# A change to a kernel

A Trainium2 kernel in raw Bass. Each change is traced through the code before it is run; then its result is given, and at the end why.

## The inputs

From the reference program:

~~~python
kernel_name = 'mk_conv_preact_d4_conv_nhwc128_r2_9071e2'
~~~

The reference program's inputs, by name, type and shape:

~~~text
x: float32 [16, 48, 48, 64]
L0_conv_Wf: float32 [64, 132]
L0_conv_bf: float32 [132]
L0_conv_k0: float32 [3, 3, 1, 64]
L0_conv_k1: float32 [5, 5, 1, 64]
L0_conv_k2: float32 [7, 7, 1, 64]
L0_conv_Wh: float32 [64, 64]
L0_conv_bh: float32 [64]
L0_conv_gamma: float32 [64]
L0_conv_beta: float32 [64]
L0_conv_Wp: float32 [64, 64]
L0_conv_bp: float32 [64]
L1_conv_ln_w: float32 [64]
L1_conv_ln_b: float32 [64]
L1_conv_w1: float32 [512, 64]
L1_conv_w2: float32 [64, 256]
L2_conv_A_kernel: float32 [64, 7, 7]
L2_conv_B_kernel: float32 [64, 7, 7]
L2_conv_gate_A_kernel: float32 [64, 7, 7]
L2_conv_gate_B_kernel: float32 [64, 7, 7]
L2_conv_W_out: float32 [64, 64]
L2_conv_b_out: float32 [64]
L3_conv_kernel: float32 [3, 3, 64, 64]
L3_conv_bias: float32 [64]
L3_conv_offset_w: float32 [3, 3, 64, 18]
L3_conv_offset_b: float32 [18]
~~~

## The kernel

This version passes the check below. Parts that the changes do not touch are left out, as marked.

~~~python
import concourse.bass as bass
from concourse import mybir
from collections import namedtuple
from contextlib import ExitStack
FP32 = mybir.dt.float32
BF16 = mybir.dt.bfloat16
I32 = mybir.dt.int32
U32 = mybir.dt.uint32
ALU = mybir.AluOpType
ACT = mybir.ActivationFunctionType
AX = mybir.AxisListType
B, H, W, C = 16, 48, 48, 64
# ... lines 13 to 16 left out
J = HW // 128
# ... lines 18 to 24 left out
ORG0 = tuple(m - 2 * PITCH * r for m, r in zip(MID0, RD0))
# ... lines 26 to 37 left out
NI = 4
NGRP = B // NI
RW = NR + 6
R0 = 2
KK = 9
# ... lines 43 to 48 left out
        self.eng, self.sem, self.base, self.n = eng, sem, 0, 0
    def start(self, base):
        self.base, self.n = base, 0
# ... lines 52 to 112 left out
def phase_prep(nc, T):
    I = T.ins
    with ExitStack() as ctx:
# ... lines 116 to 140 left out
        parts = sb("parts", [128, 3, 2, C], BF16)
# ... lines 142 to 234 left out
        def _(dve):
# ... lines 236 to 274 left out
            for k in range(3):
                link(v.tensor_copy(parts[:, k, :, :], wb))
                if k < 2:
                    link(v.tensor_tensor(wb, wb, parts[:, k, :, :], ALU.subtract))
            link(v.tensor_copy(hm[:, :, 0, :], parts[:, 0, :, :]))
            link(v.tensor_copy(hm[:, :, 1, :], parts[:, 1, :, :]))
            for a in range(2):
                link(v.tensor_copy(hw[:, 0:2, a, :], wab[:, :, :]))
                link(v.tensor_copy(hw[:, 2:4, a, :], parts[:, 2, :, :]))
# ... lines 284 to 332 left out
class GroupNorm:
# ... lines 334 to 346 left out
    def use(self, G, stage, m):
        return G * self.USES + stage * NI + m
    def of(self, P, offset, m):
        return P.G * self.USES + 2 * NI + 2 * P.first + offset + m
# ... lines 351 to 389 left out
def pair_dma(nc, eng, tile, dram, n, sem, load):
    for h, part in enumerate(halves(tile)):
        side = dram[bass.ds(n, 1), h, :, :, :].rearrange("a w r c -> (a w) r c")
        with nc.allow_non_contiguous_dma(reason="256-byte rows"):
            eng.dma_start(part, side).then_inc(sem, 16) if load else eng.dma_start(side, part).then_inc(sem, 16)
def bank(t, np_, shape):
# ... lines 396 to 399 left out
    sizes = dict(zip("abc", shape))
# ... lines 401 to 413 left out
class Stages:
    COUNT = 6
    def __init__(self, nc, ctx):
        self.sem = sems(nc, ctx, "stage").stage
# ... lines 418 to 421 left out
class StageA:
# ... lines 423 to 440 left out
    def load(self, sp, G, m):
        S = self.S
        pair_dma(self.nc, sp, self.xs[:, m % 2, :, :], self.xd, G * NI + m, (S.a_x_in0, S.a_x_in1)[m % 2], True)
    def first(self, sp, G):
# ... lines 445 to 447 left out
        self.load(sp, G, 0)
        self.load(sp, G, 1)
    def sp(self, sp, G, k, copied):
# ... lines 451 to 458 left out
        if k == 0:
            self.st.enter(sp, G, 0)
            if G == 0:
                self.first(sp, 0)
# ... lines 463 to 466 left out
        if 1 <= k <= 2:
            sp.wait_ge(S.a_used, NI * G + k)
            self.load(sp, G, k + 1)
        if k >= 2:
            store(k - 2)
        if k == 3:
            self.after.first(sp, G)
# ... lines 474 to 477 left out
    def act(self, act, G, k, between):
        nc, T, S, gn = self.nc, self.T, self.S, self.gn
        x_in, q_out = (S.a_x_in0, S.a_x_in1), (S.a_q_out0, S.a_q_out1)
# ... lines 481 to 484 left out
        if k < NI and p == 0:
            act.wait_ge(x_in[k % 2], 80 * G + 16 + 32 * (k // 2 + 1))
            gn.act_square(act, self.xs[:, k % 2, :, :], self.sq[:, :, :], gn.use(G, 0, k))
            if k == 0:
                between()
        if 1 <= k <= NI and p == 0:
            for g in range(6):
# ... lines 492 to 494 left out
                if g == 0:
                    between()
        if k < NI and p == 1:
            gn.act_std(act, PP, gn.use(G, 0, k))
        if k > NI or (k == 0 and p):
            between()
        if 1 <= k <= NI and p:
            if m >= 2 and p == 1:
                act.wait_ge(q_out[m % 2], 64 * G + 32)
            for g in (0, 1) if p == 1 else (2, 3):
# ... lines 505 to 508 left out
                if g % 2 == 0:
                    between()
# ... lines 511 to 544 left out
    def dve(self, dve, link, G, k):
        nc, T, S, gn, v = self.nc, self.T, self.S, self.gn, self.nc.vector
        x_in = (S.a_x_in0, S.a_x_in1)
# ... lines 548 to 555 left out
        if k < NI and p == 0:
            dve.wait_ge(x_in[k % 2], 80 * G + 16 + 32 * (k // 2 + 1))
# ... lines 558 to 573 left out
class StageB:
# ... lines 575 to 592 left out
    def load(self, sp, l, q):
        T = self.T
        for hi in range(2):
            src = bass.AP(T.zlw.tensor, T.zlw.offset + ORG0[l] - PITCH * hi + 4 * q * W * ZL0,
                          [[ZL0 - 1, W], [W * ZL0, 4], [1, LB[l]]])
            dst = halves(self.tt[:, q % 2, OB[l]:OB[l] + 4 * LB[l]])[hi].rearrange("p (c t) -> p c t", c=4)
            sp.dma_start(dst, src).then_inc(self.t_in[l][q % 2], 16)
    def first(self, sp, G):
# ... lines 601 to 603 left out
        for q in range(2):
            for l in range(3):
                self.load(sp, l, q)
    def sp(self, sp, G, k):
# ... lines 608 to 610 left out
        for l in range(3):
            q = k + 1 - l
            if 2 <= q < 16:
                sp.wait_ge(self.full[l], 16 * G + q - 1)
                self.load(sp, l, q)
        if k == 16:
            self.after.first(sp, G)
# ... lines 618 to 653 left out
    def act(self, act, G, k, between):
# ... lines 655 to 673 left out
        between()
# ... lines 675 to 707 left out
class StageC:
# ... lines 709 to 734 left out
        base = 0 if k == 0 else per + 2 * per * (k - 1)
# ... lines 736 to 739 left out
    def load_x(self, sp, G, m):
        S = self.S
        pair_dma(self.nc, sp, self.xs[:, m % 2, :, :], self.xd, G * NI + m, (S.c_x_in0, S.c_x_in1)[m % 2], True)
    def first(self, sp, G):
# ... lines 744 to 747 left out
        for u in range(2):
            self.load_q(sp, G, u)
            self.load_x(sp, G, u)
    def sp(self, sp, G, k):
# ... lines 752 to 761 left out
        if k >= 2:
# ... lines 763 to 765 left out
            if m < 2:
                sp.wait_ge(out[m % 2], 64 * G + 32)
                sp.wait_ge(self.gn.S.gn_reduced, self.gn.use(G, 1, m) + 1)
                self.load_x(sp, G, m + 2)
        if k == 4:
            self.after.load(sp, G, 0)
            self.after.load(sp, G, 1)
        if k == 5:
            for u in range(2):
                sp.wait_ge(out[u], 64 * (G + 1))
            self.after.load(sp, G, 2)
# ... lines 777 to 822 left out
    def act(self, act, G, k, between):
# ... lines 824 to 827 left out
        if not (1 <= k <= NI and p == 0 or k < NI and p == 1):
            between()
        if 1 <= k <= NI and p == 0:
            t2 = self.turns(k, True, 6)
            for g in range(6):
                act.wait_ge(S.c_t_full, 48 * G + t2 + g + 1)
                nc.scalar.activation(self.xt[:, 4 * g:4 * g + 4, :], self.pst[g % 2][0:C + 1, :, :], ACT.Copy).then_inc(S.c_t_free, 1)
                if g == 0:
                    between()
        u, t1 = k % 2, self.turns(k, False, 6)
        if k < NI and p == 1:
            act.wait_ge(S.c_gw, NI * G + k + 1)
            nc.scalar.activation(T.wh[C:C + 1, u, :], self.psw[C:C + 1, 0:C], ACT.Copy).then_inc(S.c_gwr, 1)
            between()
# ... lines 842 to 858 left out
    def dve(self, dve, link, G, k):
        nc, T, S, gn, v = self.nc, self.T, self.S, self.gn, self.nc.vector
        x_in, q_in = (S.c_x_in0, S.c_x_in1), (S.c_q_in0, S.c_q_in1)
# ... lines 862 to 864 left out
        if 1 <= k <= NI and p == 2:
            m, m2 = k - 1, self.turns(k, True, 3)
            u = m % 2
            dve.wait_ge(x_in[u], 80 * G + 16 + 32 * (m // 2 + 1))
# ... lines 869 to 906 left out
class StageL:
# ... lines 908 to 910 left out
    F = 4 * C
    def __init__(self, nc, ctx, tmp, T, st, gn, pb):
        def sb(name, shape, dt=FP32):
            return tmp.enter_context(nc.sbuf_tensor("l_" + name, shape, dt))
        F = self.F
# ... lines 916 to 939 left out
    def load(self, sp, G, m):
        with self.nc.allow_non_contiguous_dma(reason="256-byte rows"):
            src = self.sd[bass.ds(G * NI + m, 1), :, :, :].rearrange("a p j c -> (a p) j c")
            sp.dma_start(self.xs[:, m % 3, :, :], src).then_inc(self.lin[m % 3], 16)
    def loaded(self, eng, G, m):
        eng.wait_ge(self.lin[m % 3], 16 * (NI // 3 * (m // 3) + 1) + 16 * (2 if m % 3 == 0 else 1) * G)
    def sp(self, sp, G, k):
# ... lines 947 to 951 left out
        if k >= self.HEAD + self.PER and p == 2 or m == NI:
# ... lines 953 to 956 left out
            if m + 3 < NI:
                sp.wait_ge(out[m % 2], 32 * G + 16)
                self.load(sp, G, m + 3)
# ... lines 960 to 1026 left out
    def act(self, act, G, k, between):
# ... lines 1028 to 1056 left out
        if k == 0:
            self.st.enter(act, G, 3)
            between()
            square_h(0)
            std_h(0)
        if k == 1:
            layer_norm(0)
            h_out(0)
            between()
        m, p = divmod(k - self.HEAD, self.PER)
        if m == NI:
            between()
# ... lines 1069 to 1071 left out
        if p == 3 or p == 6 and not ahead:
            between()
        if p == 0:
            for j in range(J):
# ... lines 1076 to 1078 left out
                if j == 0:
                    between()
        if p == 1:
            between()
        if p == 2:
# ... lines 1084 to 1087 left out
            between()
# ... lines 1089 to 1092 left out
        if p == 4:
            upto(act, S.l_o_full, 3 * (NI * G + m))
            for q in range(3):
                g_out(m, q)
                if q == 0:
                    between()
        if p == 5:
            for q in range(3, 6):
                g_out(m, q)
                if q == 3:
                    between()
        if p == 6 and ahead:
            h_out(m + 1)
            between()
# ... lines 1107 to 1211 left out
class StageD:
# ... lines 1213 to 1215 left out
    def __init__(self, nc, ctx, tmp, T, st, gn, pb):
# ... lines 1217 to 1221 left out
        self.x_in, self.p_in = (S.n_in0, S.n_in1), (S.d_x0, S.d_x1)
        self.px = sb("px", [KP, 2, BR, BC_, C])
        self.wd = sb("wd", [KP, C, 3, WIN])
        self.gas = sb("gas", [WIN, C, 4])
        xs1 = sb("xs1", [NH, NR + 6, C])
        xs0 = sb("xs0", [NH, NR + 6, C])
        self.xs = [t[:, :, :] for t in (xs0, xs1)]
        self.xo = sb("xo", [NH, HC, 4, C])
        self.c1 = self.px[0:C, 0, 0, 0:6, :].rearrange("p b c -> p (b c)")
        self.sq, self.eg = T.spare, T.gate
        self.ab = T.spare.rearrange("p j c -> p (j c)").rearrange("p (c k) -> p c k", c=C)
        self.psx = [t.rearrange("p (c k) -> p c k", k=64) for t in (pb[0][0:NPAT, :], pb[1][0:NPAT, :])]
        self.pga = pb[2][0:WIN, 0:256].rearrange("p (c k) -> p c k", k=4)
        self.pgt = pb[2][0:C, 256:256 + 4 * WIN].rearrange("p (a b k) -> p a b k", a=2, b=2)
        self.psn = pb[4][:, 6 * C:8 * C]
    def sp(self, sp, P, k):
        nc, T, S = self.nc, self.T, self.S
        k, p = divmod(k, 4)
        if p:
            return
        def load_x(m):
            xs, d, sem = self.xs[m % 2], T.x2[P.base + m], self.x_in[m % 2]
            row = list(xs.ap[0])[0]
            for h, w0, n, x in ((0, 3, NR + 3, 0), (0, 0, 3, W - 3), (1, 0, NR + 3, NR - 3), (1, NR + 3, 3, 0)):
                dst = apv(xs, h * row + w0 * C, [[2 * row, H], [1, n * C]])
                sp.dma_start(dst, apv(d, x * C, [[W * C, H], [1, n * C]])).then_inc(sem, 16)
        def store(m):
            xo, d = self.xo[:, :, :, :], T.xh[P.first + m]
            row = list(xo.ap[0])[0]
            step = (YD * BC_ * C, HC * YD * BC_ * C)
            rows = [((ym - 3) % 4, 4, BR, ym, (ym + 1) // 4, 0) for ym in range(4)]
            rows += [(H - 3, 1, 3, 0, 0, 1), (0, 1, 1, 3, 12, 1), (1, 1, 2, 0, 13, 1)]
            for y, dy, n, ym, yd, across in rows:
                if not across:
                    yd = (y + 3) // 4
                for h in range(2):
                    src = apv(xo, (2 * y + h) * row, [[2 * dy * row, n], [4 * C, HC], [1, 4 * C]])
                    dst = apv(d, ym * step[1] + yd * BC_ * C + 4 * C * h, [[step[1] if across else BC_ * C, n], [step[0], HC], [1, 4 * C]])
                    sp.dma_start(dst, src).then_inc(S.n_out, 16)
        def patches(m):
            d = T.xh[P.first + m]
            step = YD * BC_ * C
            for r in (0, 4, 8):
                n = HC * min(4, HR - r)
                src = apv(d, r // 4 * BC_ * C, [[step, n], [1, NPAT * C]])
                sp.dma_start(self.px[HC * r:HC * r + n, m % 2, :, :, :].rearrange("p a b c -> p (a b c)"), src).then_inc(self.p_in[m % 2], 16)
        if k == 0:
# ... lines 1269 to 1275 stand in the diff
                    sp.wait_ge(S.n_out, 224 * (P.base + 1))
                    patches(0)
                if P.turn == 0:
                    src = apv(T.zl2, part * (C // 2) * 3 * ZL2, [[1, KP], [ZL2, 3 * C // 2], [1, WIN]])
                    sp.dma_start(dst.rearrange("p c s w -> p (c s) w"), src).then_inc((S.d_wd0, S.d_wd1)[part], 16)
                else:
                    n = C // 2 * 3 * WIN
                    sp.dma_start(dst.rearrange("p c s w -> p (c s w)"), T.wdx[:, part * n:part * n + n]).then_inc((S.d_wd0, S.d_wd1)[part], 16)
            if P.n > 2:
                load_x(2)
        if k < P.n:
            sp.wait_ge(S.n_done, P.base + k + 1)
            store(k)
        if 1 <= k < P.n:
            sp.wait_ge(S.n_out, 224 * (P.base + k + 1))
            if k >= 2:
                sp.wait_ge(S.d_conv, P.base + k - 1)
            patches(k)
            if k + 2 < P.n:
                load_x(k + 2)
        if P.turn == 0 and k == P.n:
            for sem in (S.d_wd0, S.d_wd1):
                sp.wait_ge(sem, 16)
            sp.dma_start(T.wdx, self.wd[:, :, :, :].rearrange("p c s w -> p (c s w)")).then_inc(S.d_kept, 16)
        if P.turn == 0 and k == P.n + 2:
            sp.wait_ge(S.d_kept, 16)
        if k == P.n + 2:
            self.st.leave(sp)
    def pe(self, pe, P, k):
        nc, T, S, gn = self.nc, self.T, self.S, self.gn
        k, p = divmod(k, 4)
        m, n = k - 2, k - 1
        px = self.px[:, m % 2, :, :, :].rearrange("p a b c -> p (a b) c")
        def conv(c):
            if m == 0 and c % 4 == 0:
                pe.wait_ge((S.d_wd0, S.d_wd1)[c // 4], 16 * (P.turn + 1))
            upto(pe, S.d_bt, 8 * (P.base + m) + c - 1)
            for i in range(8):
                ch = 8 * c + i
                rhs = apv(self.wd[:, ch, 0:2, :], 0, [list(self.wd[:, :, :, :].ap[0]), [WIN, 2], [HC, PR], [1, PC]])
                out = self.psx[c % 2][:, i, 0:2 * NPOS].rearrange("p (s a b) -> p s a b", s=2, a=PR)
                last = split_mm_32(nc, out, px[:, :, ch], rhs)
# ... lines 1318 to 1328 stand in the diff
                gn.pe_sum(pe, self.psn, NH, gn.of(P, 0, k))
        if 0 <= m < P.n and p == 3:
            if n >= 2:
                pe.wait_ge(S.d_gc, P.base + P.turn + n - 1)
            for ch in range(C):
                rhs = self.px[:, m % 2, 0:BR:BR - 1, 0:BC_:BC_ - 1, ch]
                last = nc.tensor.matmul(self.pga[:, ch, :].rearrange("p (a b) -> p a b", a=2), self.wd[:, ch, 2, :], rhs, start=True, stop=True)
            if n == 1:
                last.then_inc(S.d_ga, 1)
                pe.wait_ge(S.d_ga, P.base + P.turn + 1)
                pe.sem_inc(S.d_conv, 1)
        if n >= 2 and p == (0 if m == P.n else 3):
            if m == P.n:
                pe.wait_ge(S.d_gc, P.base + P.turn + n - 1)
            for s in range(4):
                last = nc.tensor.transpose(self.pgt[:, s // 2, s % 2, :], self.gas[:, :, s], T.ident[0:WIN, 0:WIN])
            last.then_inc(S.d_ga, 1)
            pe.wait_ge(S.d_ga, P.base + P.turn + n)
            if m < P.n:
                pe.sem_inc(S.d_conv, 1)
        if k == P.n + 2 and p == 0:
            self.st.leave(pe)
    def act(self, act, P, k, between):
        nc, T, S, gn = self.nc, self.T, self.S, self.gn
# ... lines 1353 to 1359 stand in the diff
        def gate(c):
            turn = 8 * (P.base + m) + c
            act.wait_ge(S.d_c, turn + 1)
            upto(act, S.d_bt, turn - 1)
# ... lines 1364 to 1374 stand in the diff
            between()
            gate(2 * p + 1)
            if p == 0 and k < P.n:
                square()
            if p == 2 and k < P.n:
                gn.act_std(act, NH, gn.of(P, 0, k))
        if n >= 1 and p == (0 if m == P.n else 3):
            act.wait_ge(S.d_ga, P.base + P.turn + n)
            if n >= 2:
                for pr in range(2):
                    dst = apv(T.zz, (P.first + n - 2) * 96 + pr * 48 + 41, [list(T.zz.ap[0]), [PC, 2], [-2 * PC, PR], [-1, PC]])
                    got = self.pgt[:, pr, :, :]
                    src = apv(got, 0, [list(got.ap[0]), [WIN, 2], [HC, PR], [1, PC]])
                    last = nc.scalar.activation(dst, src, ACT.Sigmoid)
            if m < P.n:
                last = nc.scalar.activation(self.gas[:, :, :], self.pga, ACT.Copy)
            last.then_inc(S.d_gc, 1)
        if 0 <= m < P.n and p == 3:
            ab, i = self.ab, P.base + m
            upto(act, S.d_h, i)
            if k < P.n:
                act.wait_ge(gn.S.gn_reduced, gn.of(P, 0, k) + 1)
            act.wait_ge(S.d_bt, 8 * (i + 1))
            nc.scalar.activation(ab, T.H[:, P.first + m, :, :], ACT.Abs).then_inc(S.d_abs, 1)
            act.wait_ge(S.d_abs, i + 1)
            nc.scalar.activation(ab, ab, ACT.Exp, scale=-1.0).then_inc(S.d_exp, 1)
            act.wait_ge(S.d_exp, i + 1)
            nc.scalar.activation(ab, ab, ACT.Ln, bias=1.0).then_inc(S.d_sp, 1)
        if k == P.n + 2 and p == 0:
            act.wait_ge(S.d_at, P.turn + 1)
            zz = T.zz[:, 96 * P.first:96 * (P.first + P.n)]
            nc.scalar.activation(zz, zz, ACT.Sigmoid).then_inc(S.d_e2, 1)
            act.wait_ge(S.d_e2, P.turn + 1)
            self.st.leave(act)
    def dve(self, dve, link, P, k):
        nc, T, S, gn, v = self.nc, self.T, self.S, self.gn, self.nc.vector
        k, p = divmod(k, 4)
# ... lines 1412 to 1418 stand in the diff
            gn.dve_scale(dve, link, NH, i)
            link(v.tensor_tensor(xs, xs, gn.rows(gn.a, NH, NR + 6), ALU.mult))
            upto(dve, S.n_out, 224 * (P.base + k))
            src = apv(xs, 0, [list(xs.ap[0]), [C, HC], [PC * C, 4], [1, C]])
            gd = gn.d[0:NH, :]
            v.tensor_tensor(self.xo[:, :, :, :], src, apv(gd, 0, [list(gd.ap[0]), [0, HC], [0, 4], [1, C]]), ALU.add).then_inc(S.n_done, 1)
# ... lines 1425 to 1431 stand in the diff
        if 0 <= m < P.n:
            for c in (2 * p, 2 * p + 1):
                turn = 8 * (P.base + m) + c
                dve.wait_ge(S.d_e, turn + 1)
                v.tensor_tensor(T.H[:, P.first + m, 8 * c:8 * c + 8, :], self.psx[c % 2][:, :, NPOS:2 * NPOS], self.eg[:, c % 2, :, :], ALU.mult)\
                    .then_inc(S.d_bt, 1)
                if c == 0 and m >= 1:
                    self.final(dve, P, m - 1)
                if c == 3 and k < P.n:
                    sums()
                if c == 5 and k < P.n:
                    gn.dve_var(dve, link, self.psn, NH, gn.of(P, 0, k))
            if k < P.n and p == 3:
                normalise()
        if m == P.n and p == 0:
            self.final(dve, P, P.n - 1)
        if k == P.n + 2 and p == 0:
            dve.wait_ge(S.d_gc, P.base + P.turn + P.n + 1)
            ap = bc(T.apatch[:, :, :, :, :].rearrange("c a r b w -> c (a r b w)"), [C, P.n, 96], 1)
            c1, zz = self.c1[:, 0:96 * P.n], T.zz[:, 96 * P.first:96 * (P.first + P.n)]
            z4 = zz.rearrange("c (m k) -> c m k", m=P.n)
            v.tensor_tensor(z4, z4, ap, ALU.mult).then_inc(S.d_at, 1)
            dve.wait_ge(S.d_e2, P.turn + 1)
            link(v.tensor_scalar(c1, zz, -1.0, 1.0, ALU.mult, ALU.add))
            link(v.scalar_tensor_tensor(zz, c1, 1.0, zz, ALU.add, ALU.mult))
            link(v.tensor_tensor(c1, c1, c1, ALU.mult))
            link(v.scalar_tensor_tensor(zz, c1, 1.0, zz, ALU.add, ALU.mult))
            link(v.tensor_tensor(c1, c1, c1, ALU.mult))
            link(v.scalar_tensor_tensor(zz, c1, 1.0, zz, ALU.add, ALU.mult))
            v.tensor_scalar(zz, zz, 256.0 / 255.0, None, ALU.mult).then_inc(S.d_zz, 1)
            dve.wait_ge(S.d_zz, P.turn + 1)
            self.st.leave(dve)
    def final(self, dve, P, m):
        T, S, v = self.T, self.S, self.nc.vector
        i = P.base + m
        dve.wait_ge(S.d_sp, i + 1)
        h = T.H[:, P.first + m, :, :]
        v.scalar_tensor_tensor(h, h, 0.0, self.ab, ALU.max, ALU.add).then_inc(S.d_h, 1)
        dve.wait_ge(S.d_h, i + 1)
# ... lines 1471 to 1476 stand in the diff
            return tmp.enter_context(nc.sbuf_tensor("f_" + name, shape, dt))
        self.nc, self.T, self.st, self.gn = nc, T, st, gn
        self.S = sems(nc, ctx, "f_in0 f_in1 f_pad f_one f_ta_full f_ta_free f_zz f_m_full f_m_free f_y_full f_y_free f_x3 f_xn f_dup f_off f_o_free "
                               "f_idx f_cw f_x3_out f_edge f_table f_i_out")
        S = self.S
        self.x_in = (S.f_in0, S.f_in1)
        self.xs = sb("xs", [NH, 2, NR, C])
        self.sq = sb("sq", [NH, NR, C])
        self.xn = sb("xn", [NH, NR, 2, C])
        self.ht = sb("ht", [C + 2, HW])
        self.xall = sb("xall", [128, 2, 2 * XW])
        self.xlr = [self.xall[:, u, 0:XW] for u in range(2)]
        self.xc = [self.xall[0:C + 1, u, XW:2 * XW] for u in range(2)]
        self.ys = sb("ys", [128, 3, J, 18])
        self.pos = sb("pos", [128, J, KK, 2])
        self.fl = sb("fl", [128, J, KK, 2])
        self.wf = sb("wf", [128, J, KK, 2])
        self.idf = sb("idf", [128, J, KK])
        self.idx = sb("idx", [128, J * KK], U32)
        self.cw = sb("cw", [128, J, KK, 4])
        self.pth = [pb[k][0:C, 0:3 * NPAT].rearrange("p (i a b) -> p i a b", i=3, a=BR) for k in range(2)]
        self.pta = [bank(pb[k], 128, (4, NH)) for k in range(2)]
        self.pm = bank(pb[2], NH, (8, C))
        self.py = bank(pb[3], 128, (J // 2, 54))
        self.po = bank(pb[4], 128, (J, KK, 2))
        self.psn = pb[4][:, J * KK * 2:J * KK * 2 + 2 * C]
        self.tab = [t.rearrange("(y x) k -> y x k", y=H + 1) for t in T.table]
    @staticmethod
    def table_of(P, k):
        return k // 3 if k % 3 == 2 and k // 3 < P.n else None
    @staticmethod
    def placed(P, k):
        return k // 3 - 2 if k % 3 == 2 and 2 <= k // 3 < P.n + 2 else None
    @staticmethod
    def turn_h(j):
        return 0 if j == 0 else 14 * j - 6
    @staticmethod
    def turn_x(P, m):
        return 14 * m + 16 if m < P.n - 1 else 14 * m + 8
    def sp(self, sp, P, k):
        nc, T, S = self.nc, self.T, self.S
        j, p = divmod(k, 3)
        def side(t, m):
            return t[bass.ds(P.base + m, 1), :, :].rearrange("a (p j) c -> (a p) j c", p=NH)
        def load(m):
            sp.dma_start(self.xs[:, m % 2, :, :], side(T.x2, m)).then_inc(self.x_in[m % 2], 16)
        def table(m):
            xn = self.xn[:, :, 0, :]
            row = list(xn.ap[0])
            for dy in range(2):
                for dx in range(2):
                    for h in range(2):
                        dst = self.tab[P.base + m][1 - dy:1 - dy + H, 1 - dx + NR * h:1 - dx + NR * h + NR, (2 * dy + dx) * C:(2 * dy + dx + 1) * C]
                        src = apv(xn, h * row[0], [[2 * row[0], H], [2 * C, NR], [1, C]])
                        with nc.allow_non_contiguous_dma(reason="256-byte rows"):
                            sp.dma_start(dst, src).then_inc(S.f_table, 16)
        def edges(m):
            t = self.tab[P.base + m].rearrange("y x (k c) -> y x k c", k=4)
            with nc.allow_non_contiguous_dma(reason="borders"):
                for y, k0 in ((0, 0), (H, 2)):
                    sp.dma_start(t[y, :, k0:k0 + 2, :].rearrange("x k c -> x (k c)"), apv(T.zgap, 0, [[2 * C, W + 1], [1, 2 * C]])).then_inc(S.f_edge, 16)
                for k4 in range(4):
                    y, x = (1 if k4 < 2 else 0), (0 if k4 % 2 == 0 else W)
# ... lines 1540 to 1547 stand in the diff
            for m in range(P.n):
                edges(m)
        if p == 2 and j < P.n:
            sp.wait_ge(S.f_x3, P.base + j + 1)
            sp.dma_start(side(T.x3, j), self.xs[:, j % 2, :, :]).then_inc(S.f_x3_out, 16)
            sp.wait_ge(S.f_xn, P.base + j + 1)
            table(j)
            if j + 2 < P.n:
                sp.wait_ge(S.f_x3_out, 16 * (P.base + j + 1))
                load(j + 2)
        if p == 2 and 2 <= j < P.n + 2:
            m = j - 2
            n = P.base + m
            sp.wait_ge(S.f_idx, P.base + m + 1)
            sp.dma_start(T.idx[bass.ds(n, 1), :, :].rearrange("a p k -> (a p) k"), self.idx[:, :]).then_inc(S.f_i_out, 16)
            sp.wait_ge(S.f_cw, P.base + m + 1)
            sp.dma_start(T.cw[bass.ds(n, 1), :, :].rearrange("a p k -> (a p) k"), self.cw[:, :, :, :].rearrange("p j k c -> p (j k c)")).then_inc(S.f_i_out, 16)
        if k == 3 * P.n + 3 and P.G + 1 < NGRP:
            self.after.first(sp, P.G + 1)
        if k == 3 * P.n + 6:
            sp.wait_ge(S.f_x3_out, 16 * (P.base + P.n))
            sp.wait_ge(S.f_table, 128 * (P.base + P.n))
            sp.wait_ge(S.f_edge, 96 * (P.base + P.n))
            sp.wait_ge(S.f_i_out, 32 * (P.base + P.n))
            self.st.leave(sp)
    def pe(self, pe, P, k):
        nc, T, S, gn = self.nc, self.T, self.S, self.gn
        ident = T.ident[0:NH, 0:NH]
        j, p = divmod(k, 3)
        a, b, c = j, j - 1, j - 2
        def h_turn(m, g):
            upto(pe, S.f_ta_free, 14 * P.base + self.turn_h(m) + g - 1)
            for i in range(3):
                last = nc.tensor.transpose(self.pth[g % 2][:, i, :, :].rearrange("p a b -> p (a b)"), T.H[:, P.first + m, :, 3 * g + i], ident)
            last.then_inc(S.f_ta_full, 1)
        def x_turn(g):
            if g == 0:
                pe.wait_ge(S.f_dup, P.base + b + 1)
                pe.wait_ge(S.f_pad, 32 * (P.turn + 1))
            upto(pe, S.f_ta_free, 14 * P.base + self.turn_x(P, b) + g - 1)
            for i in range(4):
                last = nc.tensor.transpose(self.pta[g % 2][:, i, :], self.xn[:, 4 * g + i, :, :].rearrange("p a c -> p (a c)"), ident)
            last.then_inc(S.f_ta_full, 1)
        def out_turn(g):
            if g == 0:
# ... lines 1593 to 1618 left out
        if k == 0:
            self.st.enter(pe, P.G, P.stage + 1)
            pe.wait_ge(S.f_one, P.turn + 1)
        new, mid, old = a < P.n, 0 <= b < P.n, 0 <= c < P.n
# ... lines 1623 to 1625 left out
        if p == 0:
            if old:
# ... lines 1628 to 1631 left out
        if p == 1:
            if new:
# ... lines 1634 to 1636 left out
            if old:
                taps(1, 0, 4)
            if new:
# ... lines 1640 to 1642 left out
            if old:
                taps(1, 4, 9)
            if new:
# ... lines 1646 to 1649 left out
        if p == 2:
            if old:
                combine()
            if new:
# ... lines 1654 to 1660 left out
    def act(self, act, P, k, between):
# ... lines 1662 to 1668 left out
            nc.scalar.activation(dst, self.py.rearrange("p t (d k) -> p t d k", d=3), ACT.Copy).then_inc(S.f_y_free, 1)
        def moves(g):
            if g == 0:
                if b < 2:
                    act.wait_ge(S.f_pad, 32 * (P.turn + 1))
                else:
                    act.wait_ge(S.f_y_full, 2 * (P.base + b - 1))
            act.wait_ge(S.f_ta_full, 14 * P.base + self.turn_x(P, b) + g + 1)
            def move(p0, shift, j0, j1, q0, qs):
                t = (self.xlr if shift else self.xc)[b % 2][p0:p0 + C, :]
                n = (NH - q0 + qs - 1) // qs
                dst = apv(t, PAD + shift + 4 * g + j0 + NR * q0, [list(t.ap[0]), [1, j1 - j0], [NR * qs, n]])
                return nc.scalar.activation(dst, self.pta[g % 2][p0:p0 + C, j0:j1, q0:NH:qs], ACT.Copy)
            move(0, 0, 0, 4, 0, 1)
            if g < 5:
                move(0, 1, 0, 4, 0, 1)
            else:
                move(0, 1, 0, 3, 0, 1)
                move(0, 1, 3, 4, 0, 2)
            if g:
                last = move(C, -1, 0, 4, 0, 1)
            else:
                move(C, -1, 1, 4, 0, 1)
                last = move(C, -1, 0, 1, 1, 2)
            last.then_inc(S.f_ta_free, 1)
        def h_moves(m):
            if m:
                act.wait_ge(S.f_m_full, 3 * (P.base + m))
            for g in range(8):
                act.wait_ge(S.f_ta_full, 14 * P.base + self.turn_h(m) + g + 1)
                base = (PR - 1 - g // 2) * W + PC - 1 - 3 * (g % 2)
                hd = self.ht[0:C, :]
                dst = apv(hd, base, [list(hd.ap[0]), [-1, 3], [PR * W, BR], [PC, BC_]])
                nc.scalar.activation(dst, self.pth[g % 2], ACT.Copy, bias=1e-6 * 255.0 / 256.0, scale=255.0 / 256.0).then_inc(S.f_ta_free, 1)
        if k == 0:
            self.st.enter(act, P.G, P.stage + 1)
        new, mid, old = a < P.n, 0 <= b < P.n, 0 <= c < P.n
        if k == 0:
            h_moves(0)
        if p == 0:
            if new:
                between()
            if old:
                taps(0)
# ... lines 1713 to 1718 stand in the diff
            if not mid and new:
                between()
            if mid:
                moves(2)
                between()
                moves(3)
            if old:
                taps(1)
                if not mid:
                    between()
            if new:
                act.wait_ge(S.f_x3, P.base + a + 1)
                gn.act_square(act, self.xs[:, a % 2, :, :], self.sq[:, :, :], gn.of(P, P.n, a))
            if mid:
                moves(4)
                moves(5)
        if p == 2 or k == 3 * P.n + 6:
            between()
        if p == 2 and new:
            gn.act_std(act, NH, gn.of(P, P.n, a))
            if a + 1 < P.n:
                h_moves(a + 1)
            act.wait_ge(S.f_xn, P.base + a + 1)
            nc.scalar.activation(self.xn[:, :, 1, :], self.xn[:, :, 0, :], ACT.Copy).then_inc(S.f_dup, 1)
        if k == 3 * P.n + 6:
            act.wait_ge(S.f_y_free, 2 * (P.base + P.n))
            self.st.leave(act)
    def dve(self, dve, link, P, k):
        nc, T, S, gn, v = self.nc, self.T, self.S, self.gn, self.nc.vector
        j, p = divmod(k, 3)
        xs = self.xs[:, j % 2, :, :]
        if k == 0:
            self.st.enter(dve, P.G, P.stage + 1)
            v.memset(self.ht[C:C + 2, :], 1.0).then_inc(S.f_one, 1)
# ... lines 1753 to 1759 stand in the diff
            dve.wait_ge(S.f_m_free, 3 * (P.base + j) + 3)
            dve.sem_inc(S.f_x3, 1)
            gn.dve_sums(dve, NH, xs, self.sq[:, :, :], gn.of(P, P.n, j))
        if p == 2 and j < P.n:
            i = gn.of(P, P.n, j)
            gn.dve_var(dve, link, self.psn, NH, i)
            gn.dve_scale(dve, link, NH, i)
            upto(dve, S.f_table, 128 * (P.base + j))
            if j:
                dve.wait_ge(S.f_ta_full, 14 * P.base + self.turn_x(P, j - 1) + 6)
            xn = self.xn[:, :, 0, :]
            link(v.tensor_tensor(xn, xs, gn.rows(gn.a, NH, NR), ALU.mult))
            v.tensor_tensor(xn, xn, gn.rows(gn.d, NH, NR), ALU.add).then_inc(S.f_xn, 1)
            dve.wait_ge(S.f_xn, P.base + j + 1)
            if j + 1 < P.n:
                self.corners(dve, P, j + 1)
        if p == 2 and 2 <= j < P.n + 2:
            self.places(dve, link, P, j - 2)
        if k == 3 * P.n + 6:
            self.st.leave(dve)
    def corners(self, dve, P, m):
        T, S, v = self.T, self.S, self.nc.vector
        dve.wait_ge(S.f_ta_free, 14 * P.base + self.turn_h(m) + 8)
        hd, zz = self.ht[0:C, :], T.zz[:, 96 * (P.first + m):96 * (P.first + m) + 96].rearrange("c (a r b w) -> c a r b w", a=2, r=PR, b=2)
        for a in range(2):
            at = apv(hd, a * (H - PR) * W, [list(hd.ap[0]), [W, PR], [W - PC, 2], [1, PC]])
            last = v.tensor_tensor(at, at, zz[:, a, :, :, :], ALU.mult)
        last.then_inc(S.f_zz, 1)
    def places(self, dve, link, P, m):
        nc, T, S, v = self.nc, self.T, self.S, self.nc.vector
        MAGIC = 1.5 * 2.0 ** 23
        dve.wait_ge(S.f_off, P.base + m + 1)
        upto(dve, S.f_i_out, 32 * (P.base + m))
        pos, fl, wf, wm = (a[:, :, :, :] for a in (self.pos, self.fl, self.wf, self.pos))
        idf = self.idf[:, :, :]
        v.tensor_tensor(pos, self.po, T.grid[:, :, :, :], ALU.add).then_inc(S.f_o_free, 1)
        dve.wait_ge(S.f_o_free, P.base + m + 1)
        link(v.tensor_scalar(pos, pos, -1.0, float(H), ALU.max, ALU.min))
        link(v.tensor_scalar(fl, pos, MAGIC, MAGIC, ALU.add, ALU.subtract))
        link(v.tensor_tensor(wf, fl, pos, ALU.is_gt))
        link(v.tensor_tensor(fl, fl, wf, ALU.subtract))
        link(v.tensor_scalar(fl, fl, float(H - 1), None, ALU.min))
        link(v.tensor_tensor(wf, pos, fl, ALU.subtract))
        link(v.tensor_scalar(wm, wf, -1.0, 1.0, ALU.mult, ALU.add))
# ... lines 1804 to 1810 left out
class Deform:
    TILES = B * J
    PARTS = ((0, 4), (4, KK))
# ... lines 1814 to 1837 left out
    def load(self, sp, i, F, tables, places):
        nc, T, S, f = self.nc, self.T, self.S, F.S
        u = i % 2
        sp.wait_ge(f.f_edge, 96 * next(P.base + P.n for group in PARTS for P in group if P.base + P.n >= tables))
        sp.wait_ge(f.f_table, 128 * tables)
        sp.wait_ge(f.f_x3_out, 16 * tables)
        sp.wait_ge(f.f_i_out, 32 * places)
        if i >= 2:
            sp.wait_ge(S.e_vw, 2 * (J * (i - 1) + 1) + 4)
            sp.wait_ge(S.e_out, 16 * (i - 1))
        if i == 0:
            sp.wait_ge(S.e_res, 1)
        sp.dma_start(self.idx[:, u, :], T.idx[i]).then_inc(self.i_in[u], 16)
        sp.dma_start(self.cws[:, u, :, :].rearrange("p j k -> p (j k)"), T.cw[i]).then_inc(self.i_in[u], 16)
        with nc.allow_non_contiguous_dma(reason="256-byte rows"):
            sp.dma_start(self.xr[:, u, :, :], self.x3t[i]).then_inc(self.xr_in[u], 16)
# ... lines 1854 to 1858 left out
    def pool(self, pool, t):
# ... lines 1860 to 1864 left out
        for part, (q0, q1) in enumerate(self.PARTS):
# ... lines 1866 to 1893 left out
                last = nc.tensor.matmul(dst, vw[:, a, 2 * q:2 * q + nq, :].rearrange("p k c -> p (k c)"), T.ident[:, :],
                                        start=(a == 0), stop=(a == n - 1), is_transpose=True)
        last.then_inc(S.e_v_full, 1)
    def act_begin(self, act):
        pass
    def copy(self, act, t):
        nc, S = self.nc, self.S
        act.wait_ge(S.e_v_full, t + 2)
        nc.scalar.activation(self.vt[:, :, :], self.psv, ACT.Copy)
        nc.scalar.activation(self.vt5[0:C, :], self.psw, ACT.Copy).then_inc(S.e_v_free, 1)
    def dve_begin(self, dve):
        self.nc.vector.memset(self.vt5[C:C + 1, :], 1.0).then_inc(self.S.e_one, 1)
        dve.sem_inc(self.S.e_vw, 4)
    def weigh(self, dve, t):
        nc, S, v = self.nc, self.S, self.nc.vector
        m, j = divmod(t, J)
        u, k = m % 2, t % self.NB
        half = j // (J // 2)
        if j % (J // 2) == 0:
            if j == 0:
                dve.wait_ge(self.i_in[u], 32 * (m // 2 + 1))
            dve.wait_ge(S.e_vw, 2 * t + 4)
            src = self.cws[:, u, J // 2 * half:J // 2 * (half + 1), :]
            v.tensor_copy(self.cwp.rearrange("p j k c -> p j (k c)"), src).then_inc(S.e_cw, 1)
            dve.wait_ge(S.e_cw, 2 * m + half + 1)
        dve.wait_ge(S.e_v_full, t)
        for part, (k0, k1) in enumerate(self.PARTS):
            dve.wait_ge(self.gin[k][part], (t // self.NB + 1) * (k1 - k0) * 16)
            w = self.cwp[:, j % (J // 2), k0:k1, :]
            dst = self.vw[t % 2][:, :, k0:k1, :].rearrange("p a k c -> p k a c")
            v.tensor_tensor(dst, self.gb[k][:, 4 * k0:4 * k1, :].rearrange("p (k a) c -> p k a c", a=4),
                            bc(w, [128, k1 - k0, 4, C], 3), ALU.mult).then_inc(S.e_vw, 1)
        dve.wait_ge(S.e_vw, 2 * (t + 1) + 4)
        vw = self.vw[t % 2]
        if t in self.whole:
            dve.sem_inc(S.e_add, 1)
        else:
            v.tensor_tensor(vw[:, 0:2, :, :], vw[:, 0:2, :, :], vw[:, 2:4, :, :], ALU.add).then_inc(S.e_add, 1)
    def result(self, dve, r):
        S, v = self.S, self.nc.vector
        m, q = divmod(r, 3)
        u = m % 2
        if q == 0:
            dve.wait_ge(self.xr_in[u], 16 * (m // 2 + 1))
        dve.wait_ge(S.e_o_full, r + 1)
# ... lines 1939 to 1955 stand in the diff
        for s, kind in enumerate((StageA, StageB, StageC, StageL)):
            for k, w in enumerate(kind.STEPS):
                order.append((s, G, k, w))
                if kind is StageL and k == StageL.HEAD + 2 * StageL.PER + 2:
                    order.append((4, group[0], 0, StageD.steps(group[0].n)[0]))
        for c, P in enumerate(group):
            order += [(4, P, k, w) for k, w in enumerate(StageD.steps(P.n)) if w and k]
            last = [(5, P, k, w) for k, w in enumerate(StageF.steps(P.n))]
            if c + 1 < len(group):
                last.insert(-1, (4, group[c + 1], 0, StageD.steps(group[c + 1].n)[0]))
            order += last
    return order
def plan():
    steps = sequence()
    clock, starts, n = 0.0, [], 0
    for s, P, k, w in steps:
        clock += w
        if s == 5 and StageF.placed(P, k) is not None:
# ... lines 1974 to 1980 stand in the diff
    def copy():
        nonlocal copies
        if copies < min(tiles - 1, last + 1):
            copies += 1
            return copies - 1
    def tile(t):
        nonlocal tiles
        c = copy()
        if c is not None:
            order.append(("copy", c))
        if t >= 3 and (t - 3) % 6 == 5:
            order.append(("result", (t - 3) // 6))
        if t <= last:
            order.append(("weigh", t))
        if 2 <= t <= last + 2:
            order.append(("products", t - 2))
        if 1 <= t <= last + 1:
            order.append(("turns", t - 1))
        tiles = t + 1
        if loaded < ready and (loaded < 2 or tiles >= J * (loaded - 1) + 6):
            load()
        if tiles >= J * (stored + 1) + 5:
            store()
    def load():
        nonlocal loaded
        order.append(("load", loaded, tables, ready))
        loaded += 1
    def store():
        nonlocal stored
        order.append(("store", stored))
        stored += 1
    for s, P, k, w in steps:
        order.append(("stage", s, P, k, copy()))
        clock += w
        if s == 5:
            tables += StageF.table_of(P, k) is not None
            if StageF.placed(P, k) is not None:
                if tiles == J * loaded:
                    due = clock + 24.0
                ready += 1
        if loaded < ready and (loaded < 2 or tiles >= J * (loaded - 1) + 6):
            load()
        while tiles < J * loaded and due <= clock:
            if s == 3:
                whole.add(tiles)
            tile(tiles)
            due += spaces[(tiles - 1) // (NI * J)]
# ... lines 2028 to 2030 left out
def body(nc, T):
    with ExitStack() as ctx:
# ... lines 2033 to 2043 left out
        for name in "abcldf":
            with ExitStack() as tmp:
# ... lines 2046 to 2048 left out
                stages.append(kind(nc, ctx, tmp, T, st, *args))
        for n, stage in enumerate(stages):
            stage.after = stages[(n + 1) % len(stages)]
# ... lines 2052 to 2055 left out
        def _(sp):
            E.sp_begin(sp)
            for kind, n, *more in order:
                if kind == "stage":
                    stages[n].sp(sp, *more[:2], *([stages[1].S.b_zlw] if n == 0 else []))
                elif kind == "load":
                    E.load(sp, n, stages[5], *more)
# ... lines 2063 to 2070 left out
        def _(pe):
            E.pe_begin(pe)
            for kind, n, *more in order:
                if kind == "stage":
# ... lines 2075 to 2080 left out
        def _(act):
            for kind, n, *more in order:
                if kind == "stage":
# ... lines 2084 to 2088 left out
        def _(dve):
            link = Link(dve, dve_links)
            E.dve_begin(dve)
            for kind, n, *more in order:
                if kind == "stage":
# ... lines 2094 to 2122 left out
~~~

## The check

Each version is built for the chip and then run in the instruction-level simulator with its race detector on. The run must end, and the outputs must be finite and agree with the reference within bounds. A version can fail by a data race, a semaphore race, a deadlock, NaN or inf, wrong values, a read of memory that it has not written, or a refusal by the build. The simulator fills memory that was never written with NaN and refuses most reads of bytes that still belong to an earlier tile.

## Change 1, to the kernel above

~~~diff
--- before.py
+++ after.py
@@ -1269,7 +1269,8 @@
             load_x(0)
         if k == 1:
             self.st.enter(sp, P.G, P.stage)
-            load_x(1)
+            if P.n > 1:
+                load_x(1)
             for part in range(2):
                 dst = self.wd[:, C // 2 * part:C // 2 * (part + 1), :, :]
                 if part == 1:
@@ -1318,11 +1319,11 @@
             last.then_inc(S.d_c, 1)
         if k == 1 and p == 0:
             self.st.enter(pe, P.G, P.stage)
-        if k < 2 and p == 0:
+        if k < min(2, P.n) and p == 0:
             gn.pe_sum(pe, self.psn, NH, gn.of(P, 0, k))
         if 0 <= m < P.n:
             if p == 0:
-                pe.wait_ge(self.p_in[m % 2], 48 * (P.base // 2 + m // 2 + 1))
+                pe.wait_ge(self.p_in[m % 2], 48 * (P.seen[m % 2] + m // 2 + 1))
             conv(2 * p)
             conv(2 * p + 1)
             if k < P.n and p == 2:
@@ -1353,7 +1354,7 @@
         k, p = divmod(k, 4)
         m, n = k - 2, k - 1
         def square():
-            act.wait_ge(self.x_in[k % 2], 64 * (P.base // 2 + k // 2 + 1))
+            act.wait_ge(self.x_in[k % 2], 64 * (P.seen[k % 2] + k // 2 + 1))
             if m >= 1:
                 act.wait_ge(S.d_h, P.base + m)
             gn.act_square(act, self.xs[k % 2][:, 3:NR + 3, :], self.sq, gn.of(P, 0, k))
@@ -1364,11 +1365,11 @@
             nc.scalar.activation(self.eg[:, c % 2, :, :], self.psx[c % 2][:, :, 0:NPOS], ACT.Sigmoid).then_inc(S.d_e, 1)
         if k == 1 and p == 0:
             self.st.enter(act, P.G, P.stage)
-        if k < 2 and p == 0:
+        if k < min(2, P.n) and p == 0:
             square()
         if not 0 <= m < P.n:
             between()
-        if k < 2 and p == 0:
+        if k < min(2, P.n) and p == 0:
             gn.act_std(act, NH, gn.of(P, 0, k))
         if 0 <= m < P.n:
             gate(2 * p)
@@ -1412,7 +1413,7 @@
         m = k - 2
         xs = self.xs[k % 2]
         def sums():
-            dve.wait_ge(self.x_in[k % 2], 64 * (P.base // 2 + k // 2 + 1))
+            dve.wait_ge(self.x_in[k % 2], 64 * (P.seen[k % 2] + k // 2 + 1))
             gn.dve_sums(dve, NH, xs[:, 3:NR + 3, :], self.sq, gn.of(P, 0, k))
         def normalise():
             i = gn.of(P, 0, k)
@@ -1425,7 +1426,7 @@
             dve.wait_ge(S.n_done, P.base + k + 1)
         if k == 1 and p == 0:
             self.st.enter(dve, P.G, P.stage)
-        if k < 2 and p == 0:
+        if k < min(2, P.n) and p == 0:
             sums()
             gn.dve_var(dve, link, self.psn, NH, gn.of(P, 0, k))
             normalise()
@@ -1471,6 +1472,8 @@
 class StageF:
     @staticmethod
     def steps(n):
+        if n == 1:
+            return [10, 14, 6] + [12, 16, 6] + [12, 10, 8] + [1]
         return [10, 14, 6] + [16, 22, 6] + [22, 26, 6] * (n - 2) + [16, 20, 6] + [12, 10, 8] + [1]
     def __init__(self, nc, ctx, tmp, T, st, gn, pb):
         def sb(name, shape, dt=FP32):
@@ -1540,8 +1543,8 @@
                     sp.dma_start(t[y:y + H, x, k4, :], apv(T.zgap, 0, [[C, H], [1, C]])).then_inc(S.f_edge, 16)
         if k == 0:
             self.st.enter(sp, P.G, P.stage + 1)
-            load(0)
-            load(1)
+            for m in range(min(2, P.n)):
+                load(m)
             for u in range(2):
                 sp.dma_start(self.xall[:, u, :], T.xpad).then_inc(S.f_pad, 16)
         if k == 1:
@@ -1713,6 +1716,8 @@
                 if not new:
                     between()
             if mid:
+                if not new and not old:
+                    between()
                 moves(0)
                 moves(1)
         if p == 1:
@@ -1753,7 +1758,7 @@
         if k == 0:
             self.corners(dve, P, 0)
         if p == 1 and j < P.n:
-            dve.wait_ge(self.x_in[j % 2], 16 * (P.base // 2 + j // 2 + 1))
+            dve.wait_ge(self.x_in[j % 2], 16 * (P.seen[j % 2] + j // 2 + 1))
             for g in range(3):
                 dve.wait_ge(S.f_m_full, 3 * (P.base + j) + g + 1)
                 v.tensor_tensor(xs[:, 8 * g:8 * g + 8, :], xs[:, 8 * g:8 * g + 8, :], self.pm, ALU.add).then_inc(S.f_m_free, 1)
@@ -1939,17 +1944,17 @@
         dve.wait_ge(S.e_v_free, min(6 * r + 7, self.TILES))
         xr = self.xr[:, u, 6 * q:6 * q + 6, :]
         v.tensor_tensor(xr, xr, self.pso, ALU.add).then_inc(S.e_res, 1)
-Part = namedtuple("Part", "G first n base turn stage")
+Part = namedtuple("Part", "G first n base turn stage seen")
 def parts_of(sizes):
-    parts, turn = [], 0
+    parts, turn, seen = [], 0, (0, 0)
     for G, group in enumerate(sizes):
         first, parts_of_group = 0, []
         for n in group:
-            parts_of_group.append(Part(G, first, n, G * NI + first, turn, 4 + 2 * len(parts_of_group)))
-            first, turn = first + n, turn + 1
+            parts_of_group.append(Part(G, first, n, G * NI + first, turn, 4 + 2 * len(parts_of_group), seen))
+            first, turn, seen = first + n, turn + 1, (seen[0] + (n + 1) // 2, seen[1] + n // 2)
         parts.append(parts_of_group)
     return parts
-PARTS = parts_of([(NI,)] * (NGRP - 1) + [(2, 2)])
+PARTS = parts_of([(NI,)] * (NGRP - 1) + [(1, 1, 2)])
 def sequence():
     order = []
     for G, group in enumerate(PARTS):
@@ -1974,7 +1979,7 @@
             if n % NI == 0:
                 starts.append(clock)
             n += 1
-    spaces = [(b - a) / (NI * J) for a, b in zip(starts, starts[1:])] + [9.0]
+    spaces = [(b - a) / (NI * J) for a, b in zip(starts, starts[1:])] + [12.0]
     whole = set()
     order, clock, due, tiles, ready, loaded, tables, stored, copies = [], 0.0, 0.0, 0, 0, 0, 0, 0, 0
     last = Deform.TILES - 1
~~~

### Trace

1. Inventory of the hunks, in order.
- StageD.sp: `load_x(1)` now only if `P.n > 1` (xs1, n_in1).
- StageD.pe: the prologue `gn.pe_sum` is bounded by `min(2, P.n)`; the wait on `p_in` uses `P.seen`.
- StageD.act: the `x_in` wait uses `P.seen`; `square` and `act_std` are bounded by `min(2, P.n)`.
- StageD.dve: the same two edits.
- StageF.steps: a ten-entry list for n = 1.
- StageF.sp: loads limited to `min(2, P.n)`.
- StageF.act: one more `between()` for a mid-only step at p = 0.
- StageF.dve: the `f_in` wait uses `P.seen`.
- Part gains `seen`; the last group becomes (1, 1, 2); the last tile space becomes 12.0.

2. Values of `parts_of`. Three parts of n = 4 give turns 0, 1, 2 and seen (6, 6). Then X: first 0, base 12, turn 3, stage 4, seen (6, 6). Y: first 1, base 13, turn 4, stage 6, seen (7, 6). Z: first 2, n 2, base 14, turn 5, stage 8, seen (8, 6). The final tally is (9, 7), 16 images in all.

3. Do the parity counters match? Slots go by local m. X loads image 0 into xs0: n_in0 rises from 6·64 to 7·64, and the wait is 64·(6+0+1). Y waits for 64·8 and Z k=0 for 64·9; Z k=1 waits n_in1 64·(6+0+1), where no load by X or Y touched n_in1. The old `P.base // 2` would give 6 for Y, so the tuple is needed and right. `p_in` adds 3·16 = 48 per patch and `f_in` 16 per load, with the same tally.

4. StageD.sp at n = 1. k=0: load_x(0), wait n_done base+1, store(0). The store's `rows` has 4+3 = 7 entries, times 2 is 14 DMAs, 224. k=1: enter, n_out ≥ 224·(base+1), patches(0), wd from wdx. `if k < P.n` and `1 <= k < P.n` are both false. k=3: leave. No second image is touched, and the wd wait is 16·(turn+1) with one load per turn.

5. StageD gate counters at n = 1. k=2, p=3: pga matmuls, d_ga becomes base+turn+1, and d_conv rises by one. ACT copies gas, and d_gc becomes base+turn+1. k=3, p=0: m == P.n, PE waits for that d_gc, transposes, d_ga +2; ACT writes zz at block first+n-2 = first, d_gc +2. DVE waits `P.base + P.turn + P.n + 1` = base+turn+2. The part adds two and base+turn also grows by two, so Y starts level.

6. Could c1 hit live patches? c1 lies in px slot 0, and at n = 1 the last image also sits in slot 0, unlike n = 2. The last px readers are the pga matmuls. PE completes matmuls in program order, the last increments d_ga, ACT waits for it and then increments d_gc, and DVE writes c1 only after d_gc. That chain covers every px read.

7. The H path at n = 1. DVE does c = 0..7 for m = 0, d_bt reaches 8·(i+1); ACT waits for that, then Abs, Exp, Ln, d_sp. `final` runs at m == P.n with d_sp ≥ i+1. `c1[:, 0:96]`, z4 as [C, 1, 96] and apatch broadcast to [C, 1, 96] agree in shape.

8. GroupNorm order. `of` gives 2·first + offset + m: X uses 0 in D, 1 in F; Y uses 2, 3; Z uses 4, 5, 6, 7. No gap, no repeat, in issue order. The prologue conditions on PE, ACT and DVE are the same, so no engine waits for a skipped image 1.

9. StageF step count at n = 1: 3+3+3+1 = 10, so k = 0..9, and 3·1+6 = 9 is the last. table_of fires at k=2, placed at k=8. Both counts advance once per image.

10. Is `between` called once per step? j=0: p=0 new, p=1 `not mid and new`, p=2 always. j=1 is mid only: p=0 takes the added call, p=1 calls after moves(2), p=2. j=2 is old only: p=0 and p=1 through `if not new` and `if not mid`. k=9: one call. For n ≥ 2 a mid step always has new or old, so the added line is silent. StageD at k=1 and k=3 calls through `not 0 <= m < P.n`. No copy is lost or doubled.

11. Transposes in StageF. n = 1: h turns 0..7, turn_x = 14·0+8 = 8, x turns 8..13, total 14 = 14·n. moves(0) waits 14·base+9. f_pad: two DMAs of 16 per turn, waited at 32·(turn+1); both slots are covered although slot 1 is unused. The PE body deciding where the x turns stand in a mid-only step (1623 to 1660) is left out.

12. The early StageD step of Y and Z, issued before the last StageF step. It has no enter. Its buffers are xs0, xo, T.spare and psn; xs1 and px wait for k=1. These are the same buffers the early step used with (2, 2), but that is no proof. SBUF sizes: D before xs0 holds px, wd, gas, xs1. With the dimensions inferred from the code (BR 12, BC_ 8, WIN 42), that is 49152+32256+1024+7680 = 90112 bytes. F's tensors come to roughly 90 KB with an XW near 2400, and XW is in a part left out. Neither size depends on n. In bank pb[4] `pe_sum` follows DVE's sums, which stand after `places` in DVE order, so po's read is finished first.

13. Can the early step race with the old ab in T.spare? The last reader is `final`, before D's leave; F's enter separates it from the next square. xo is guarded by `upto(dve, S.n_out, 224 * (P.base + k))`.

14. Deform.load. f_edge is 96·(base+n) of the first part reaching `tables`: 13, 14, 16. Each edges(m) gives (2+4)·16 = 96, all issued at k=1 of that part, before its table at k=2. Leave waits for all f_edge, f_table, f_x3_out and f_i_out, so increments of different parts do not mix. No cycle appears.

15. Space 12.0 only moves tiles. load(i) needs e_out 16·(i-1); store(i-2) is emitted at tiles ≥ 18(i-1)+5, load at +6. Result 3s+2 falls in tile 18s+20, before the store at tiles 18s+23. Any spacing keeps that order.

16. Stage numbers 8 and 9 exceed COUNT = 6, but only in the last group, so no later G collides. The Stages bodies are left out, and StageD.steps too; whether it suits n = 1 is not visible.

17. Weighing. No printed line fails. The riskiest new access is c1 over px slot 0, closed by `dve.wait_ge(S.d_gc, P.base + P.turn + P.n + 1)`. The remaining doubt is the unseen PE order for a mid-only step and StageD.steps(1), where a mistake would most likely hang. The forecast is a pass.

Verdict before the run: it passes the check (chance of passing: 80 in 100).

### Result

The version passed the check. It also gave the right result on a Trainium2 chip.

## Why change 1 passed

A near version deadlocked:

~~~text
DeadlockException: Deadlock detected!
simulate(): machine quiescent with 42 timeline(s) still parked — deadlock:
  core 0 I-2036: parked on SemWait { wait: SyncWait { sync_type: semaphore, id: 233, ant_name: Some("f_idx"), wait_mode: sem_ge_imm, wait_value: Some(13), wait_reg: None }, receive_overhead_ns: 0 }
  core 0 I-34658: parked on SemWait { wait: SyncWait { sync_type: semaphore, id: 112, ant_name: Some("e_v_free"), wait_mode: sem_ge_imm, wait_value: Some(210), wait_reg: None }, receive_overhead_ns: 29 }
[cut]
~~~

From that version to this one:

~~~diff
--- before.py
+++ after.py
@@ -1717,4 +1717,6 @@
                     between()
             if mid:
+                if not new and not old:
+                    between()
                 moves(0)
                 moves(1)
~~~

The most fragile place is ACT's share of the plan. `plan()` runs `order.append(("stage", s, P, k, copy()))`, so almost any stage step can carry one Deform copy. Judging by the `between` arguments and the traced branches, ACT performs that copy only when the step calls `between()`; the dispatch lines in `body` are left out.

A part with n = 1 creates a kind of step that n ≥ 2 never has. For j = 1, `new` is 1 < 1, `mid` is true and `old` is false. At p = 0 the older calls stand under `if new:` and under `if old:` with `if not new:`, so neither fires. The added `if not new and not old:` under `if mid:` makes the call before `moves(0)`. The other steps of the part each make one call.

The near version lacks just those lines. A copy carried by that step is lost, and with it one increment of `e_v_free` from `copy`. The message shows a wait for `e_v_free` at 210 that is never met. It also shows one for `f_idx` at 13, which fits SP's `sp.wait_ge(S.f_idx, P.base + m + 1)` with base 12 and m = 0, the first single-image part. That DVE was held behind the missing copy before `places` is likely; the message does not name the chain. The rule, one call per ACT step, comes from the code and the message.

The trace in hindsight. The forecast was right. Step 10 decided it: it walked j = 0, 1, 2 and k = 9 and found one call in each, the added one in the mid-only step. Recounted: `seen` (6, 6), (7, 6), (8, 6); 14 stores giving 224; ten StageF steps; f_edge parts ending at 13, 14 and 16.

Step 17 named `c1` over px as the riskiest access, while the near run shows the copy count was the fragile place. Step 11 left the PE order of the mid-only step open, and step 16 left StageD.steps(1) and the Stages bodies open; all rest on left-out lines, and the pass settles them for this configuration, on the chip as to the result. Step 12's StageF size rested on a guessed XW; the build accepted the space.

To carry over. When a software pipeline is cut to a part with one image, list the new combinations of `new`, `mid` and `old`, and check that each step still calls the interleaved-work hook exactly once.
